# Two transformer layers: linear attention, experts, softmax attention, ternary feed-forward

A Trainium2 kernel in raw Bass, and a series of changes to it. Each change is traced through the code, then its result is given.

The kernel runs its phases one after another on a residual held in `m.x`, each phase a block in which the engines follow their own instruction streams and are ordered only by semaphores. In `softmax_maxima_and_ffn` the tensor engine interleaves three streams of matmuls: `up` and `down` of a feed-forward network with 16 hidden chunks for each of four token tiles, and `maxima`, which computes 12 blocks of attention scores per chunk. The scalar engine applies `Gelu` to each `up` bank and copies the result to fp16 in `hh`; the vector engine forms the remainder `hl` and reduces each score block to row maxima. `gelu_done`, `hi_done`, `lo_done` and `down_done` order the feed-forward buffers, and `sc_done` with `max_done` passes the score banks between the tensor and vector engines. `max_done` starts with credits, so that scores can run ahead of the reductions.

## The inputs

The reference program's inputs, by name, type and shape:

~~~text
L0_attn_x: float32 [2, 1024, 512]
L0_attn_qw: float32 [512, 512]
L0_attn_qb: float32 [512]
L0_attn_kw: float32 [512, 512]
L0_attn_kb: float32 [512]
L0_attn_vw: float32 [512, 512]
L0_attn_vb: float32 [512]
L0_attn_gw: float32 [512, 512]
L0_attn_gb: float32 [512]
L0_attn_ow: float32 [512, 512]
L0_attn_ob: float32 [512]
L0_ffn_Wr: float32 [32, 512]
L0_ffn_br: float32 [32]
L0_ffn_W1: float32 [32, 256, 512]
L0_ffn_W2: float32 [32, 512, 256]
L0_ffn_Ws1: float32 [512, 512]
L0_ffn_Ws2: float32 [512, 512]
L1_attn_wq: float32 [512, 512]
L1_attn_wk: float32 [128, 512]
L1_attn_wv: float32 [128, 512]
L1_attn_wo: float32 [512, 512]
L1_ffn_w1: float32 [2048, 512]
L1_ffn_b1: float32 [2048]
L1_ffn_w2: float32 [512, 2048]
L1_ffn_b2: float32 [512]
~~~

## The kernel

This version passes the check below. Parts that the changes do not touch are left out, as marked.

~~~python
from contextlib import ExitStack
import numpy as np
import concourse.bass as bass
from concourse import mybir
F32 = mybir.dt.float32
F16 = mybir.dt.float16
ALU = mybir.AluOpType
ACT = mybir.ActivationFunctionType
AX = mybir.AxisListType
P = 128
B, T, D = 2, 1024, 512
N = B * T
DC = D // P
TT = 512
NT = N // TT
NJ = N // P
EPS = 1e-5
E, M = 32, 256
G, KG, K = 8, 4, 6
SHARED = 2
EA = E + SHARED
EG = 2
NG = EA // EG
MC = M // P
WE = DC * M + MC * D
LO = 64
SCALE_ROUTE = 2.5
XS = 16.0
WS = 64.0
GS = 64.0
HS = 1.0 / 16.0
# ... lines 32 to 37 left out
def sum_magnitudes(dve, m, i):
# ... lines 39 to 41 left out
    dve.wait_ge(m.parts, i + 1)
    dve.tensor_reduce(m.whole[:, i:i + 1], m.part[:, :], AX.X, ALU.add).then_inc(m.summed, 1)
def layer_norm(nc, m, tag):
    ctx = ExitStack()
    with ctx:
        xc = ctx.enter_context(nc.sbuf_tensor(f"{tag}_centred", [P, NT, DC, TT], F32))
        sq = ctx.enter_context(nc.sbuf_tensor(f"{tag}_squares", [P, 2, DC, TT], F32))
        var = ctx.enter_context(nc.sbuf_tensor(f"{tag}_var", [P, 2, TT], F32))
        root = ctx.enter_context(nc.sbuf_tensor(f"{tag}_root", [P, 2, TT], F32))
        tmp = ctx.enter_context(nc.sbuf_tensor(f"{tag}_tmp", [P, 2, TT], F32))
        rstd = ctx.enter_context(nc.sbuf_tensor(f"{tag}_rstd", [P, 2, TT], F32))
# ... lines 53 to 125 left out
            def _(sp):
                sp.dma_start(m.stage[:, :].rearrange("p (c f) -> p c f", c=DC),
                             m.d["w1T"].rearrange("(c p) f -> p c f", p=P)).then_inc(m.staged, 16)
        @block.scalar
        def _(act):
            def square(t):
                act.wait_ge(centred, t + 1)
                if t >= 2:
                    act.wait_ge(var_done, t - 1)
                act.activation(sq[:, t % 2], xc[:, t], ACT.Square).then_inc(squared, 1)
            square(0)
            for t in range(NT):
                if t + 1 < NT:
                    square(t + 1)
                act.wait_ge(eps_added, t + 1)
                if t >= 2:
                    act.wait_ge(normed, 2 * (t - 2) + 1)
                act.activation(root[:, t % 2], var[:, t % 2], ACT.Sqrt).then_inc(root_done, 1)
                act.wait_ge(normed, 2 * t + 2)
                act.activation(m.xh[:, :, t * TT:(t + 1) * TT], xc[:, t], ACT.Copy).then_inc(hi_done, 1)
        @block.gpsimd
        def _(pool):
            for t in range(NT):
                pool.wait_ge(hi_done, t + 1)
                tile = m.xh[:, :, t * TT:(t + 1) * TT]
                pool.tensor_tensor(m.xl[:, :, t * TT:(t + 1) * TT], xc[:, t], tile,
                                   ALU.subtract).then_inc(lo_done, 1)
def router(nc, m):
    ctx = ExitStack()
    with ctx:
        sb = lambda name, shape, dt=F32: ctx.enter_context(nc.sbuf_tensor("rt_" + name, shape, dt))
# ... lines 157 to 180 left out
        def _(sp):
            sp.dma_start(wr[:, :, :], m.d["WrT"].rearrange("(c p) e -> p c e", p=P)).then_inc(loaded, 16)
            sp.dma_start(br[:, :], m.d["br"]).then_inc(loaded, 16)
        @block.gpsimd
        def _(pool):
            pool.memset(m.gates[:, :], 0.0).then_inc(gate_zero, 1)
            pool.memset(m.acc[:, :, :], 0.0)
        @block.scalar
        def _(act):
            act.wait_ge(loaded, 32)
            act.activation(wr_hi[:, :, :], wr[:, :, :], ACT.Copy, scale=WS).then_inc(split, 1)
            act.wait_ge(step, 1)
            act.activation(s[:, :, :], logit[:, :, :], ACT.Sigmoid).then_inc(sig, 1)
            act.wait_ge(gate_zero, 1)
            for t in range(NT):
                act.wait_ge(turned, 4 * (t + 1))
                act.activation(m.gates[0:EA, t * TT:(t + 1) * TT], m.bank[0:EA, 1 + t, :],
                               ACT.Copy).then_inc(gate_hi, 1)
        @block.tensor
        def _(pe):
            pe.wait_ge(split, 2)
            for j in range(NJ):
                for c in range(DC):
                    xh, xl = (v[:, c, j * P:(j + 1) * P] for v in (m.xh, m.xl))
                    mm = split_product(pe, m.bank[:, 0, j * E:(j + 1) * E], xh, xl, wr_hi[:, c, :],
                                       wr_lo[:, c, :], c == 0, c == DC - 1)
            mm.then_inc(logits_done, 1)
            pe.wait_ge(gate_done, 1)
            for j in range(NJ):
                pe.transpose(m.bank[0:EA, 1 + j // 4, (j % 4) * P:(j % 4 + 1) * P], gate[:, j, :],
                             m.ident[:, :]).then_inc(turned, 1)
# ... lines 212 to 273 left out
def experts(nc, m):
    UNITS = EG * MC
    STEPS = NG * NT
    PIECE = EG * WE // NT
    ctx = ExitStack()
    with ctx:
        sb = lambda name, shape, dt=F32: ctx.enter_context(nc.sbuf_tensor("ex_" + name, shape, dt))
# ... lines 281 to 301 left out
        H, GB, A = 0, 2, 4
        block = ctx.enter_context(nc.Block())
        @block.sync
        def _(sp):
            for p in range(2):
                sp.dma_start(stage[:, p, :], m.d["WE"][p]).then_inc(staged, 16)
                sp.wait_ge(staged, 16 * p + 16)
            with sp.Fori(2, NG) as p:
                sp.wait_ge(staged, 16 * p)
                sp.wait_ge(split_lo, NT * p - NT)
                sp.wait_ge(split_hi, NT * p - NT)
                sp.dma_start(stage[:, bass.ds(p % 2, 1), :],
                             m.d["WE"][bass.ds(p, 1)].rearrange("a p w -> p a w")).then_inc(staged, 16)
            sp.wait_ge(staged, 16 * NG)
        def piece(buf, n):
# ... lines 317 to 320 left out
        def _(act):
# ... lines 322 to 324 left out
            def unit(n, u):
# ... lines 326 to 334 left out
                act.wait_ge(gated, k + 1)
                act.activation(hh[:, u, :], hg[:, u % 2, :], ACT.Copy).then_inc(hi_done, 1)
            with act.Fori(0, STEPS - NT) as n:
                for u in range(UNITS):
# ... lines 339 to 345 left out
        def _(dve):
# ... lines 347 to 351 left out
            def unit(n, u):
# ... lines 353 to 358 left out
                dve.wait_ge(hi_done, k + 1)
                dve.tensor_tensor(hl[:, u, :], hg[:, u % 2, :], hh[:, u, :], ALU.subtract).then_inc(lo_done, 1)
            def split(n):
                dve.wait_ge(split_hi, n + NT + 1)
# ... lines 363 to 389 left out
        def _(pe):
            pe.sem_inc(hl_free, UNITS)
            def weights(buf, n, at, width):
                if isinstance(n, int):
                    return buf[:, n // NT % 2, at:at + width]
                return buf[:, :, :].rearrange("p a w -> p (a w)")[:, bass.ds(n // NT % 2 * (EG * WE) + at, width)]
            def up(n, u, first=False):
                e, c = u // MC, u % MC
                if not first:
                    pe.wait_ge(relu_done, n * UNITS + u - 1)
                if u == 0:
                    pe.wait_ge(split_lo, n // NT * NT + NT)
                tile = n % NT
                tok = bass.ds(tile * TT, TT)
                if c == 0:
                    sel = m.sel[:, bass.ds((n // NT * EG + e) * P, P)]
                    pe.matmul(m.bank[:, GB + e, :], sel, m.gates[:, tok], start=True, stop=True).then_inc(gate_bc, 1)
                for k in range(DC):
                    at = e * WE + k * M + c * P
                    mm = split_product(pe, m.bank[:, H + u % 2, :], weights(wh, n, at, P), weights(wl, n, at, P),
                                       m.xh[:, k, tok], m.xl[:, k, tok], k == 0, k == DC - 1)
                mm.then_inc(up_done, 1)
            def down(n, u):
                e, c = u // MC, u % MC
                pe.wait_ge(lo_done, n * UNITS + u + 1)
                for d in range(DC):
                    if u == 0:
                        pe.wait_ge(acc_free, n * DC + d + 1)
                    at = e * WE + DC * M + c * D + d * P
                    mm = split_product(pe, m.bank[:, A + d, :], weights(wh, n, at, P), weights(wl, n, at, P),
                                       hh[:, u, :], hl[:, u, :], u == 0, u == UNITS - 1)
                mm.then_inc(hl_free, 1)
# ... lines 422 to 440 left out
HALF = DK // 2
HG = P // DK
NB = T // P
TB = T // TT
AS = 4.0
def linear_attention(nc, m):
    ctx = ExitStack()
    with ctx:
        sb = lambda name, shape, dt=F32: ctx.enter_context(nc.sbuf_tensor("la_" + name, shape, dt))
        W = P + 1
        SW = P + HG
        BT = NB // TB
# ... lines 453 to 466 left out
        S = sb("S", [P, 2, DC, SW])
# ... lines 468 to 488 left out
        Q, V, NUM, QT, KV = 0, 2, 3, 5, 6
        LOADS = 3 + 1 + 1 + 2 + 1
        PIECE = 2 * D
        PIECES = DC * N // PIECE
# ... lines 493 to 498 left out
        def _(sp):
            for i, w in enumerate((m.d["g0"], m.d["q0"], m.d["k0"], m.d["v0"], m.d["o0"])):
                if i >= 2:
                    sp.wait_ge(whi, i - 1)
                    sp.wait_ge(wlo, i - 1)
                if i:
                    sp.wait_ge(w_loaded, 16 * i)
                sp.dma_start(wstage[i % 2][:, :, :], w.rearrange("(c p) n -> p c n", p=P)).then_inc(w_loaded, 16)
                if i == 0:
                    sp.dma_start(cols[:, 0, :], m.d["gbT"]).then_inc(loaded, 16)
                    sp.dma_start(cols[:, 1, :], m.d["obT"]).then_inc(loaded, 16)
                    for j, bias in enumerate((m.d["qb"], m.d["kb"], m.d["vb"])):
                        sp.dma_start(rows[:, j, :], bias.partition_broadcast(P)).then_inc(loaded, 16)
                    sp.dma_start(cos[:, :, :], m.d["cos0"]).then_inc(loaded, 16)
                    sp.dma_start(sin[:, :, :, :], m.d["sin0"]).then_inc(loaded, 16)
                    sp.dma_start(mask[:, :], m.d["block_mask"]).then_inc(loaded, 16)
            sp.wait_ge(w_loaded, 16 * 5)
# ... lines 516 to 544 left out
        def _(act):
# ... lines 546 to 557 left out
            with act.Fori(0, B) as b:
# ... lines 559 to 573 left out
                for n in range(TB * DC):
                    t, c = n // DC, n % DC
                    act.wait_ge(g_mm, b * TB * DC + n + 1)
                    act.activation(gT[:, c, t * TT:(t + 1) * TT], m.bank[:, n % 2, :], ACT.Sigmoid,
                                   bias=cols[:, 0, c:c + 1], scale=1.0 / (XS * WS)).then_inc(g_sig, 1)
                exps(0)
                for j in range(NB):
# ... lines 581 to 592 left out
        def _(dve):
# ... lines 594 to 599 left out
            with dve.Fori(0, B) as b:
# ... lines 601 to 636 left out
                def divide(j):
# ... lines 638 to 642 left out
                    dve.wait_ge(den_inv, at(j))
                    to = ao[:, :].rearrange("p (b c h e) -> p b c h e", b=2, c=2, h=HG)
                    for i in range(2):
                        ins = dve.scalar_tensor_tensor(
                            to[:, i], out[:, i, :, 0:P].rearrange("p c (h e) -> p c h e", h=HG), AS,
                            rden[:, i].unsqueeze(3).broadcast_to([P, 2, HG, DK]), ALU.mult, ALU.mult)
                    ins.then_inc(divided, 1)
# ... lines 650 to 655 left out
                def add_x(t):
                    i = b * TB + t
                    for c in range(DC):
                        tok = bass.ds(i * TT, TT)
                        dve.wait_ge(o_biased, i * DC + c + 1)
                        dve.tensor_tensor(s[:, c % 2, :], s[:, c % 2, :], m.acc[:, c, tok], ALU.mult).then_inc(o_gated, 1)
                        dve.wait_ge(o_gated, i * DC + c + 1)
                        dve.tensor_tensor(m.x[:, c, tok], m.x[:, c, tok], s[:, c % 2, :], ALU.add).then_inc(x_added, 1)
                bias_qk(0)
                bias_v(0)
                turn(0)
                map_qk(0)
                for j in range(NB):
# ... lines 669 to 678 left out
                    divide(j)
                    if j and j % BT == 0:
                        add_x(j // BT - 1)
                gate(NB - 1)
                add_x(TB - 1)
        @block.tensor
        def _(pe):
            pe.wait_ge(ones_set, 1)
            with pe.Fori(0, B) as b:
                at = lambda j: b * NB + j + 1
                def project(j, ws):
                    tok = bass.ds((b * NB + j) * P, P)
                    for w in ws:
                        if j:
                            pe.wait_ge(v_biased if w == 2 else qk_biased, at(j - 1))
                        for c in range(DC):
                            mm = split_product(pe, m.bank[:, Q + w, :], m.xh[:, c, tok], m.xl[:, c, tok],
                                               w_hi[:, 1 + w, c, :], w_lo[:, 1 + w, c, :], c == 0, c == DC - 1)
                        if w:
# ... lines 698 to 706 left out
                def outer(j, h):
# ... lines 708 to 711 left out
                    for c in range(DC):
                        mm = pe.matmul(m.bank[:, KV + c // 2, c % 2 * W:(c % 2 + 1) * W],
                                       f[lo:hi, j % 2, 1, c * P:(c + 1) * P], v[lo:hi, j % 2, c, :],
                                       start=(n == 0 and c % 2 == 0), stop=True, skip_group_check=True)
                    mm.then_inc(kv_done, 1)
                def outputs(j, h):
# ... lines 718 to 743 left out
                for n in range(TB * DC):
                    t, c = n // DC, n % DC
                    tok = bass.ds(b * T + t * TT, TT)
                    if n >= 2:
                        pe.wait_ge(g_sig, b * TB * DC + n - 1)
                    for k in range(DC):
                        mm = split_product(pe, m.bank[:, n % 2, :], w_hi[:, 0, k, c * P:(c + 1) * P],
                                           w_lo[:, 0, k, c * P:(c + 1) * P], m.xh[:, k, tok], m.xl[:, k, tok],
                                           k == 0, k == DC - 1)
                    mm.then_inc(g_mm, 1)
# ... lines 754 to 756 left out
                for j in range(NB):
# ... lines 758 to 771 left out
                    outputs(j, 1)
                    if j and j % BT == 0:
                        project_out(j // BT - 1)
                turn_outputs(NB - 1)
                project_out(TB - 1)
F = 2048
FC = F // P
TERNARY = 0.7
H1, HKV, HD = 32, 8, 16
REP = H1 // HKV
HH = HD // 2
QS = 16.0
YS = 16.0
STACK = 3 * HD
FAR = 60000.0
def project_qkv(nc, m):
    ctx = ExitStack()
    with ctx:
        sb = lambda name, shape, dt=F32: ctx.enter_context(nc.sbuf_tensor("pj_" + name, shape, dt))
        WN = D + 2 * HKV * HD
# ... lines 792 to 807 left out
        UN = NT * 3
        units = [(t, w) for t in range(NT) for w in range(3)]
        QP = 4
# ... lines 811 to 833 left out
        def _(act):
            act.wait_ge(loaded, 48)
            act.activation(w_hi[:, :, :], stage[:, :, :], ACT.Copy, scale=WS).then_inc(whi, 1)
            for n, (t, w) in enumerate(units):
                rows = P if w < 2 else P // 2
                act.wait_ge(turned, n + 1)
                if n >= 2:
                    act.wait_ge(stored[n % 2], n // 2 * 16)
                act.activation(pr[0:rows, n % 2, 0], ev[0:rows, n % 2], ACT.Copy).then_inc(hi_done, 1)
                if w == 2:
                    act.wait_ge(v_mm, t + 1)
                    if t >= 2:
                        act.wait_ge(v_stored, 16 * (t - 1))
                    act.activation(v[:, t % 2], m.bank[:, 6 + t % 2, :].rearrange("p (j e) -> p j e", e=P), ACT.Copy,
                                   scale=1.0 / (XS * WS)).then_inc(v_sb, 1)
        @block.vector
        def _(dve):
# ... lines 851 to 860 left out
            def quantise(i, k):
                size = DC * F // QP
                q = (m.w1, m.w2)[i][:, :, :].rearrange("p a b -> p (a b)")[:, k * size:(k + 1) * size]
                w = m.stage[:, k * size:(k + 1) * size]
                dve.tensor_scalar(q, w, thr[:, i, 1:2], None, ALU.is_le).then_inc(below, 1)
# ... lines 866 to 895 left out
        def _(pool):
            for n, (t, w) in enumerate(units):
                rows, b = P if w < 2 else P // 2, n % 2
                pool.wait_ge(hi_done, n + 1)
                pool.tensor_tensor(pr[0:rows, b, 1], ev[0:rows, b], pr[0:rows, b, 0], ALU.subtract).then_inc(lo_done, 1)
        @block.tensor
        def _(pe):
# ... lines 903 to 908 left out
            for n, (t, w) in enumerate(units):
# ... lines 910 to 915 left out
                for i in range(2):
                    for c in range(DC):
                        ws = slice(at + i * rows, at + (i + 1) * rows)
                        mm = split_product(pe, m.bank[0:rows, 2 * (n % 2) + i, :], w_hi[:, c, ws], w_lo[:, c, ws],
                                           m.xh[:, c, t * TT:(t + 1) * TT], m.xl[:, c, t * TT:(t + 1) * TT],
                                           c == 0, c == DC - 1)
                mm.then_inc(proj, 1)
                if w == 2:
                    if t >= 2:
                        pe.wait_ge(v_sb, t - 1)
                    for j in range(4):
                        tok = slice(t * TT + j * P, t * TT + (j + 1) * P)
                        for c in range(DC):
                            ws = slice(D + HKV * HD, WN)
                            mm = split_product(pe, m.bank[:, 6 + t % 2, j * P:(j + 1) * P], m.xh[:, c, tok], m.xl[:, c, tok],
                                               w_hi[:, c, ws], w_lo[:, c, ws], c == 0, c == DC - 1)
                    mm.then_inc(v_mm, 1)
def softmax_maxima_and_ffn(nc, m, ctx):
    keep = lambda name, shape, dt=F32: ctx.enter_context(nc.sbuf_tensor("sa_" + name, shape, dt))
    m.qs = qs = keep("qs", [P, H1, T], F16)
    m.ks = ks = keep("ks", [P, B * HKV, T], F16)
    m.mx = mx = keep("mx", [P, NB, B * H1])
    m.mx2 = mx2 = keep("mx2", [P, NB // 2, B * H1])
    m.far = far = keep("far", [P, 3, P], F16)
    MU = [(i, s) for i in range(NB) for s in range(2) if s * TT < (i + 1) * P]
    NMU = len(MU)
    GT = B * HKV // NT
    FG = FC // GT
    assert FG == REP
    with ExitStack() as own:
        sb = lambda name, shape, dt=F32: own.enter_context(nc.sbuf_tensor("tf_" + name, shape, dt))
        b1 = sb("b1", [P, FC])
        b2 = sb("b2", [P, DC])
        h = sb("h", [P, 2, TT])
        hh = sb("hh", [P, 2, TT], F16)
        hl = sb("hl", [P, 2, TT], F16)
        out = [x[:, :, :].rearrange("p a n -> p (a n)").bitcast(F32) for x in (hh, hl)]
        loaded, q_loaded, zeros_set = m.sem("tf_loaded"), m.sem("sa_q_loaded"), m.sem("sa_zeros_set")
        rest_loaded = m.sem("sa_rest_loaded")
        sc_done = m.sem("sa_sc_done")
        max_done = m.sem("sa_max_done")
        up_done, gelu_done, hi_done, lo_done = (m.sem("tf_" + n) for n in ("up_done", "gelu_done", "hi_done", "lo_done"))
        down_done, sig_done, out_done = (m.sem("tf_" + n) for n in ("down_done", "sig_done", "out_done"))
        out_stored = [m.sem(f"tf_out_stored{i}") for i in range(2)]
        UP, MAX, DOWN = 0, 2, 4
        SLOTS = ((0, 0), (1, 0), (0, 1))
        block = own.enter_context(nc.Block())
        @block.sync
        def _(sp):
            flat = lambda x: x.rearrange("p h n -> p (h n)")
            def load_q(b, a, sem):
                for slot, (qp, _) in enumerate(SLOTS):
                    for i in range(2):
                        at = 64 * b + slot * HD + i * HH
                        sp.dma_start(qs[at:at + HH, a * 16:(a + 1) * 16, :], m.q_dram[a, qp, i, :, b * T:(b + 1) * T]
                                     .rearrange("(h i) n -> i h n", i=HH)).then_inc(sem, 16)
            def load_k(b, sem):
                keys = ks[:, b * HKV:(b + 1) * HKV, :]
                for slot, (_, kp) in enumerate(SLOTS):
                    for i in range(2):
                        at = 64 * b + slot * HD + i * HH
                        sp.dma_start(keys[at:at + HH], m.k_dram[kp, i, :, b * T:(b + 1) * T]
                                     .rearrange("(h i) n -> i h n", i=HH)).then_inc(sem, 16)
                at = 64 * b + STACK
                sp.dma_start(flat(keys[at:at + 16]), m.d["units"].partition_broadcast(16)).then_inc(sem, 16)
            sp.dma_start(b1[:, :], m.d["b1T"]).then_inc(loaded, 16)
            sp.dma_start(b2[:, :], m.d["b2T"]).then_inc(loaded, 16)
            sp.dma_start(far[:, :, :], m.d["far"]).then_inc(q_loaded, 16)
            load_k(0, q_loaded)
            for b in range(B):
                load_q(b, 0, q_loaded)
                at = 64 * b + STACK
                sp.dma_start(flat(qs[at:at + 16]), m.d["zeros"].partition_broadcast(16)).then_inc(q_loaded, 16)
            for b in range(B):
                load_q(b, 1, rest_loaded)
            load_k(1, rest_loaded)
            with sp.Fori(0, NT) as t:
                for d in range(DC):
                    sp.wait_ge(out_done, t * DC + d + 1)
                    sp.dma_start(m.f_dram[bass.ds(t, 1), :, d, :].rearrange("a p n -> p (a n)"), out[d % 2]).then_inc(out_stored[d % 2], 16)
            for stored in out_stored:
                sp.wait_ge(stored, NT * DC // 2 * 16)
        FIRST, REST = 1 + 7 + B * 7, B * 6 + 7
        @block.scalar
        def _(act):
            act.wait_ge(loaded, 32)
            with act.Fori(0, NT) as t:
                for f in range(FC):
                    k = t * FC + f
                    act.wait_ge(up_done, k + 1)
                    if f >= 2:
                        act.wait_ge(lo_done, k - 1)
                    act.activation(h[:, f % 2, :], m.bank[:, UP + f % 2, :], ACT.Gelu, bias=b1[:, f:f + 1],
                                   scale=1.0 / XS).then_inc(gelu_done, 1)
                    if f >= 2:
                        act.wait_ge(down_done, k - 1)
                    act.wait_ge(gelu_done, k + 1)
                    act.activation(hh[:, f % 2, :], h[:, f % 2, :], ACT.Copy).then_inc(hi_done, 1)
                act.wait_ge(down_done, t * FC + FC)
                act.wait_ge(lo_done, t * FC + FC)
                for d in range(DC):
                    if d >= 2:
                        act.wait_ge(out_done, t * DC + d - 1)
                    act.activation(h[:, d % 2, :], m.bank[:, DOWN + d, :], ACT.Sigmoid,
                                   bias=b2[:, d:d + 1]).then_inc(sig_done, 1)
                for stored in out_stored:
                    act.wait_ge(stored, (t * DC + DC) * 8)
        @block.vector
        def _(dve):
            dve.sem_inc(max_done, 2)
            for b in range(B):
                other = 64 * (1 - b)
                dve.memset(ks[other:other + 64, b * HKV:(b + 1) * HKV, :], 0.0).then_inc(zeros_set, 1)
            dve.wait_ge(loaded, 32)
            with dve.Fori(0, NT) as t:
                for f in range(FC):
                    k = t * FC + f
                    for u, (i, s) in enumerate(MU):
                        if u == NMU // 2:
                            dve.wait_ge(hi_done, k + 1)
                            dve.tensor_tensor(hl[:, f % 2, :], h[:, f % 2, :], hh[:, f % 2, :], ALU.subtract).then_inc(lo_done, 1)
                        dve.wait_ge(sc_done, k * NMU + u + 1)
                        to = mx[:, i] if s == 0 else mx2[:, i - NB // 2]
                        n = min((i + 1) * P, (s + 1) * TT) - s * TT
                        dve.tensor_reduce(to[:, bass.ds(k, 1)], m.bank[:, MAX + u % 2, 0:n], AX.X, ALU.max).then_inc(max_done, 1)
                for d in range(DC):
                    dve.wait_ge(sig_done, t * DC + d + 1)
                    if d >= 2:
                        dve.wait_ge(out_stored[d % 2], (t * DC + d // 2 * 2) * 8)
                    dve.scalar_tensor_tensor(out[d % 2], m.bank[:, DOWN + d, :], b2[:, d:d + 1],
                                             h[:, d % 2, :], ALU.add, ALU.mult).then_inc(out_done, 1)
        @block.tensor
        def _(pe):
            pe.wait_ge(zeros_set, B)
            pe.wait_ge(q_loaded, FIRST * 16)
            def up(t, f, c):
                if c == 0 and f >= 2:
                    pe.wait_ge(gelu_done, t * FC + f - 1)
                tok = bass.ds(t * TT, TT)
                w = m.w1[:, c, f * P:(f + 1) * P]
                pe.matmul(m.bank[:, UP + f % 2, :], w, m.xh[:, c, tok], start=(c == 0), stop=False)
                mm = pe.matmul(m.bank[:, UP + f % 2, :], w, m.xl[:, c, tok], start=False, stop=(c == DC - 1))
                if c == DC - 1:
                    mm.then_inc(up_done, 1)
            def down(t, f, d):
                if d == 0:
                    pe.wait_ge(lo_done, t * FC + f + 1)
                w = m.w2[:, f, d * P:(d + 1) * P]
                pe.matmul(m.bank[:, DOWN + d, :], w, hh[:, f % 2, :], start=(f == 0), stop=False)
                mm = pe.matmul(m.bank[:, DOWN + d, :], w, hl[:, f % 2, :], start=False, stop=(f == FC - 1))
                if d == DC - 1:
                    mm.then_inc(down_done, 1)
            def maxima(t, f, u):
                k = t * FC + f
                i, s = MU[u]
                pe.wait_ge(max_done, k * NMU + u + 1)
                q = qs[:, bass.ds(k % H1, 1), i * P:(i + 1) * P].squeeze(1)
                keys = lambda lo, hi: ks[:, bass.ds(t * GT + f // FG, 1), lo:hi].squeeze(1)
                base, end = s * TT, min((i + 1) * P, (s + 1) * TT)
                to = m.bank[:, MAX + u % 2, :]
                if end == (i + 1) * P:
                    end -= P
                    d = to[:, end - base:end - base + P]
                    pe.matmul(d, far[:, 0, :], far[:, 1, :], start=True, stop=False)
                    mm = pe.matmul(d, q, keys(end, end + P), start=False, stop=True)
                if end > base:
                    mm = pe.matmul(to[:, 0:end - base], q, keys(base, end), start=True, stop=True)
                mm.then_inc(sc_done, 1)
            with pe.Fori(0, NT) as t:
                for f in range(2):
                    for c in range(DC):
                        up(t, f, c)
                for f in range(FC):
                    for u in range(NMU):
                        maxima(t, f, u)
                        if u < DC and f + 2 < FC:
                            up(t, f + 2, u)
                        if NMU - DC <= u:
                            down(t, f, u - (NMU - DC))
                    if f == 0:
                        pe.wait_ge(rest_loaded, REST * 16)
                pe.wait_ge(out_done, t * DC + DC)
def softmax_weights(nc, m):
    ctx = ExitStack()
    with ctx:
        sb = lambda name, shape, dt=F32: ctx.enter_context(nc.sbuf_tensor("sw_" + name, shape, dt))
        qs, mx, far = m.qs, m.mx, m.far
        vg = sb("vg", [P, NB, 2 * HD])
        ob = sb("ob", [P, 2, TT])
        rec = sb("rec", [P, 2, 4, REP])
        pexp = m.w1[:, :, :].rearrange("p c f -> p (c f)").bitcast(F32).rearrange("p (a r n) -> p a r n", a=2, r=REP)
        places = m.w2[:, :, :].rearrange("p c d -> p (c d)")
        half = FC * D // 2
        mh = places[0:H1, 0:half].rearrange("p (b a n) -> p b a n", b=B, a=2)
        v = places[:, half:2 * half].bitcast(F32).rearrange("p (j h e) -> p j h e", j=NJ, h=HKV)
        v_loaded, ones_set = m.sem("sw_v_loaded"), m.sem("sw_ones_set")
        max_joined, turned, mhi, mlo = (m.sem("sw_" + n) for n in ("max_joined", "turned", "mhi", "mlo"))
        m_stored, m_loaded = m.sem("sw_m_stored"), m.sem("sw_m_loaded")
        st_done = m.sem("sw_st_done")
        exp_done = m.sem("sw_exp_done")
        pv_done = m.sem("sw_pv_done")
        out_free = m.sem("sw_out_free")
        vg_done, ob_done, ob_turned = m.sem("sw_vg_done"), m.sem("sw_ob_done"), m.sem("sw_ob_turned")
        rec_done = m.sem("sw_rec_done")
        WU = [(th, i) for th in range(2) for i in range(NB) if i * P < (th + 1) * TT]
        NWU = len(WU)
        RING, OUT = 3, 6
        AHEAD = 3
        block = ctx.enter_context(nc.Block())
        @block.sync
        def _(sp):
            for j in range(NJ):
                sp.dma_start(v[:, j], m.v_dram[j].rearrange("p (h e) -> p h e", e=HD)).then_inc(v_loaded, 16)
            for b in range(B):
                sp.wait_ge(mlo, 2 * b + 2)
                sp.dma_start(m.m_dram[b].rearrange("a h n -> h a n"), mh[:, b]).then_inc(m_stored, 16)
                sp.wait_ge(m_stored, 16 * b + 16)
                at = 64 * b + STACK
                sp.dma_start(qs[at:at + 2, :, :], m.m_dram[b]).then_inc(m_loaded, 16)
        @block.gpsimd
        def _(pool):
            pool.memset(vg[:, :, HD:2 * HD], 1.0).then_inc(ones_set, 1)
            pool.wait_ge(v_loaded, NJ * 16)
            for b in range(B):
                with pool.Fori(0, HKV) as g:
                    G = b * HKV + g
                    pool.wait_ge(pv_done, G * NWU + 2)
                    pool.tensor_copy(vg[:, :, 0:HD], v[:, b * NB:(b + 1) * NB, bass.ds(g, 1), :].squeeze(2)).then_inc(vg_done, 1)
        @block.tensor
        def _(pe):
            pe.wait_ge(ones_set, 1)
            def scores(b, g, n):
                th, i = WU[n]
                k = m.ks[:, bass.ds(b * HKV + g, 1), i * P:(i + 1) * P].squeeze(1)
                base, lo = th * TT, max(i * P, th * TT)
                for slot in range(2):
                    part = 2 * n + slot
                    pe.wait_ge(exp_done, (b * HKV + g) * 2 * NWU + part + 1)
                    for h in range(2):
                        q = lambda lo, hi: qs[:, bass.ds(g * REP + 2 * slot + h, 1), lo:hi].squeeze(1)
                        out, at = m.bank[:, part % RING * 2 + h, :], lo
                        if i * P >= base:
                            d = out[:, lo - base:lo - base + P]
                            pe.matmul(d, far[:, 0, :], far[:, 2, :], start=True, stop=False)
                            mm = pe.matmul(d, k, q(lo, lo + P), start=False, stop=True)
                            at += P
                        if at < base + TT:
                            mm = pe.matmul(out[:, at - base:TT], k, q(at, base + TT), start=True, stop=True)
                    mm.then_inc(st_done, 1)
            def values(b, g, n):
                th, i = WU[n]
                G = b * HKV + g
                if n == 0:
                    pe.wait_ge(vg_done, G + 1)
                if i == 0:
                    pe.wait_ge(out_free, 2 * G + th + 1)
                pe.wait_ge(exp_done, G * (2 * NWU) + 2 * n + 2 + RING)
                at = max(i * P - th * TT, 0)
                last = i == (th + 1) * 4 - 1
                for r in range(REP):
# ... lines 1176 to 1178 left out
            def turn(b, g, th):
# ... lines 1180 to 1182 left out
                mm.then_inc(ob_turned, 1)
            def steps(b, g, ns, last=False):
                for n in ns:
                    if n + 1 < NWU:
# ... lines 1187 to 1210 left out
        def _(act):
            for b in range(B):
                act.wait_ge(turned, b + 1)
                for i in range(2):
                    act.activation(mh[:, b, 0, i * TT:(i + 1) * TT], m.bank[0:H1, 2 * b + i, :], ACT.Copy,
                                   scale=-1.0 / QS).then_inc(mhi, 1)
            for b in range(B):
                with act.Fori(0, HKV) as g:
                    for n, (th, i) in enumerate(WU):
                        G = b * HKV + g
                        at = max(i * P - th * TT, 0)
                        for slot in range(2):
                            part = 2 * n + slot
                            act.wait_ge(st_done, G * (2 * NWU) + part + 1)
                            act.wait_ge(pv_done, G * NWU + n + 1)
                            act.activation(pexp[:, n % 2, 2 * slot:2 * slot + 2, at:TT],
                                           m.bank[:, part % RING * 2:part % RING * 2 + 2, at:TT], ACT.Exp,
                                           scale=1.0 / (QS * QS * HD ** 0.5)).then_inc(exp_done, 1)
        @block.vector
        def _(dve):
            dve.sem_inc(out_free, 2)
            dve.sem_inc(exp_done, RING)
            dve.sem_inc(pv_done, 2)
            late = mx[:, NB // 2:NB]
            dve.tensor_tensor(late, late, m.mx2[:, :, :], ALU.max).then_inc(max_joined, 1)
            for b in range(B):
                for i in range(2):
# ... lines 1238 to 1240 left out
            for b in range(B):
                with dve.Fori(0, HKV) as g:
                    for th in range(2):
                        G = b * HKV + g
# ... lines 1245 to 1250 left out
                        dve.wait_ge(rec_done, n)
                        y = m.y[:, b * NB + th * 4:b * NB + th * 4 + 4, bass.ds(g * REP * HD, REP * HD)]
                        dve.tensor_tensor(y.rearrange("p j (r e) -> p j r e", e=HD), o[:, :, :, 0:HD],
                                          rec[:, th].unsqueeze(3).broadcast_to([P, 4, REP, HD]), ALU.mult).then_inc(out_free, 1)
def project_out(nc, m):
    ctx = ExitStack()
    with ctx:
        sb = lambda name, shape, dt=F32: ctx.enter_context(nc.sbuf_tensor("po_" + name, shape, dt))
# ... lines 1259 to 1271 left out
        def _(sp):
            sp.dma_start(stage[:, :, :], m.d["woT"].rearrange("(c p) n -> p c n", p=P)).then_inc(loaded, 16)
            for t in range(NT):
                sp.dma_start(gate[:, t], m.f_dram[t]).then_inc(gate_loaded[t], 16)
            for t in range(NT):
                sp.wait_ge(added, DC * (t + 1))
                tok = slice(t * TT, (t + 1) * TT)
                sp.dma_start(m.outT[:, tok].rearrange("(c p) n -> p c n", p=P), m.x[:, :, tok]).then_inc(stored, 16)
            sp.wait_ge(stored, NT * 16)
        @block.scalar
        def _(act):
            act.wait_ge(loaded, 16)
            act.activation(w_hi[:, :, :], stage[:, :, :], ACT.Copy, scale=WS).then_inc(whi, 1)
            for t in range(NT):
                for c in range(DC):
                    act.wait_ge(turned, t * DC + c + 1)
                    if t:
                        act.wait_ge(o_mm, t * DC)
                    act.activation(yh[:, c, :], m.bank[:, c, :], ACT.Copy, scale=YS).then_inc(hi_done, 1)
        @block.vector
        def _(dve):
            dve.wait_ge(whi, 1)
            dve.scalar_tensor_tensor(w_lo[:, :, :], stage[:, :, :], WS, w_hi[:, :, :], ALU.mult,
                                     ALU.subtract).then_inc(wlo, 1)
            for t in range(NT):
                for c in range(DC):
                    dve.wait_ge(hi_done, t * DC + c + 1)
                    dve.scalar_tensor_tensor(yl[:, c, :], m.bank[:, c, :], YS, yh[:, c, :], ALU.mult,
                                             ALU.subtract).then_inc(lo_done, 1)
                dve.wait_ge(gate_loaded[t], 16)
                for c in range(DC):
                    n = t * DC + c
                    dve.wait_ge(o_mm, n + 1)
                    tok = slice(t * TT, (t + 1) * TT)
                    dve.scalar_tensor_tensor(s[:, c % 2, :], m.bank[:, 4 + c, :], 1.0 / (YS * WS), gate[:, t, c, :],
                                             ALU.mult, ALU.mult).then_inc(scaled, 1)
                    dve.wait_ge(scaled, n + 1)
                    dve.tensor_tensor(m.x[:, c, tok], m.x[:, c, tok], s[:, c % 2, :], ALU.add).then_inc(added, 1)
        @block.tensor
        def _(pe):
            pe.wait_ge(wlo, 1)
            for t in range(NT):
                for c in range(DC):
                    if t:
                        pe.wait_ge(lo_done, DC * (t - 1) + c + 1)
                    for j in range(4):
                        mm = pe.transpose(m.bank[:, c, j * P:(j + 1) * P], m.y[:, t * 4 + j, c * P:(c + 1) * P],
                                          m.ident[:, :])
                    mm.then_inc(turned, 1)
                pe.wait_ge(lo_done, DC * (t + 1))
                for c in range(DC):
                    if t:
                        pe.wait_ge(scaled, DC * (t - 1) + c + 1)
                    for k in range(DC):
                        mm = split_product(pe, m.bank[:, 4 + c, :], w_hi[:, k, c * P:(c + 1) * P],
                                           w_lo[:, k, c * P:(c + 1) * P], yh[:, k, :], yl[:, k, :], k == 0, k == DC - 1)
                    mm.then_inc(o_mm, 1)
def program(nc, d, outT):
    m = Shared()
    m.d, m.outT = d, outT
    with ExitStack() as ctx:
        def sb(name, shape, dt=F32, on=ctx):
            return on.enter_context(nc.sbuf_tensor("m_" + name, shape, dt))
        m.sem = lambda name: ctx.enter_context(nc.semaphore(name))
        m.bank = ctx.enter_context(nc.psum_tensor("bank", [P, 8, TT], F32))
        m.q_dram = nc.dram_tensor("q_scratch", (2, 2, 2, P, N), F16, kind="Internal").ap()
        m.k_dram = nc.dram_tensor("k_scratch", (2, 2, HKV * HH, N), F16, kind="Internal").ap()
        m.v_dram = nc.dram_tensor("v_scratch", (NJ, P, HKV * HD), F32, kind="Internal").ap()
        m.f_dram = nc.dram_tensor("f_scratch", (NT, P, DC, TT), F32, kind="Internal").ap()
        m.m_dram = nc.dram_tensor("m_scratch", (B, 2, H1, T), F16, kind="Internal").ap()
        m.x = sb("x", [P, DC, N])
        m.y = sb("y", [P, NJ, D])
        pair = m.y[:, :, :].rearrange("p j d -> p (j d)").bitcast(F16).rearrange("p (a c n) -> p a c n", a=2, c=DC)
        m.xh, m.xl = pair[:, 0], pair[:, 1]
        m.ident = sb("ident", [P, P])
        m.mean_ones = sb("mean_ones", [P, P])
# ... lines 1348 to 1350 left out
        with ExitStack() as first:
            m.acc = sb("acc", [P, DC, N], F32, first)
            with ExitStack() as routed:
                m.gates = sb("gates", [P, N], F16, routed)
                m.sel = sb("sel", [P, EA * P], F16, routed)
                with nc.Block() as block:
                    @block.sync
                    def _(sp):
                        for t in range(NT):
                            tok = slice(t * TT, (t + 1) * TT)
                            sp.dma_start(m.x[:, :, tok], d["xT"].rearrange("(c p) n -> p c n", p=P)[:, :, tok]).then_inc(m.x_loaded[t], 16)
                            if t == 0:
                                sp.dma_start(m.ident[:, :], d["ident"]).then_inc(m.const_loaded, 16)
                                sp.dma_start(m.mean_ones[:, :], d["mean_ones"]).then_inc(m.const_loaded, 16)
                                sp.dma_start(m.sel[:, :], d["sel"]).then_inc(m.const_loaded, 16)
# ... lines 1366 to 1369 left out
        with ExitStack() as late:
            m.w1 = sb("w1", [P, DC, F], F16, late)
            m.w2 = sb("w2", [P, FC, D], F16, late)
            m.staged, m.parts, m.summed = m.sem("staged"), m.sem("parts"), m.sem("summed")
            with ExitStack() as staged:
# ... lines 1375 to 1382 left out
def constants():
# ... lines 1384 to 1399 left out
    c["cos1"] = np.tile((np.cos(ang).astype(f) * scale).T, (P // HH, 1))
    c["sin1"] = np.tile((np.sin(ang).astype(f) * scale).T, (P // HH, 1))
# ... lines 1402 to 1409 left out
def layouts(i):
    t = {"xT": i["L0_attn_x"].reshape(N, D).T, "WrT": i["L0_ffn_Wr"].T,
         "br": np.broadcast_to(i["L0_ffn_br"], (P, E))}
    up = np.concatenate([i["L0_ffn_W1"], i["L0_ffn_Ws1"].reshape(SHARED, M, D)]).transpose(0, 2, 1)
    down = np.concatenate([i["L0_ffn_W2"].transpose(0, 2, 1), i["L0_ffn_Ws2"].T.reshape(SHARED, M, D)])
    up = up.reshape(NG, EG, DC, P, M).transpose(0, 3, 1, 2, 4).reshape(NG, P, EG, DC * M)
# ... lines 1416 to 1430 left out
def kernel(**inputs):
# ... lines 1432 to 1436 left out
    d = {
        k[3:]: nc.dram_tensor(k, v.shape, mybir.dt.from_np(v.dtype), kind="ExternalInput").ap()
        for k, v in arrays.items()}
    outT = nc.dram_tensor("outT", (D, N), F32, kind="ExternalOutput").ap()
# ... lines 1441 to 1444 left out
~~~

## The check

Each version is built for the chip and then run in the instruction-level simulator with its race detector on. The run must end, and the outputs must be finite and agree with the reference within bounds. A version can fail by a data race (a PSUM bank conflict among them), a semaphore race, a deadlock, NaN or inf, wrong values, a read of memory that it has not written, or a refusal by the build. The simulator fills memory that was never written with NaN and refuses most reads of bytes that still belong to an earlier tile.

## Change 1, to the kernel above

~~~diff
--- before.py
+++ after.py
@@ -957,7 +957,7 @@
         up_done, gelu_done, hi_done, lo_done = (m.sem("tf_" + n) for n in ("up_done", "gelu_done", "hi_done", "lo_done"))
         down_done, sig_done, out_done = (m.sem("tf_" + n) for n in ("down_done", "sig_done", "out_done"))
         out_stored = [m.sem(f"tf_out_stored{i}") for i in range(2)]
-        UP, MAX, DOWN = 0, 2, 4
+        UP, MAX, DOWN, RING = 0, 1, 4, 3
         SLOTS = ((0, 0), (1, 0), (0, 1))
         block = own.enter_context(nc.Block())
         @block.sync
@@ -1005,7 +1005,7 @@
                     act.wait_ge(up_done, k + 1)
                     if f >= 2:
                         act.wait_ge(lo_done, k - 1)
-                    act.activation(h[:, f % 2, :], m.bank[:, UP + f % 2, :], ACT.Gelu, bias=b1[:, f:f + 1],
+                    act.activation(h[:, f % 2, :], m.bank[:, UP, :], ACT.Gelu, bias=b1[:, f:f + 1],
                                    scale=1.0 / XS).then_inc(gelu_done, 1)
                     if f >= 2:
                         act.wait_ge(down_done, k - 1)
@@ -1022,7 +1022,7 @@
                     act.wait_ge(stored, (t * DC + DC) * 8)
         @block.vector
         def _(dve):
-            dve.sem_inc(max_done, 2)
+            dve.sem_inc(max_done, RING)
             for b in range(B):
                 other = 64 * (1 - b)
                 dve.memset(ks[other:other + 64, b * HKV:(b + 1) * HKV, :], 0.0).then_inc(zeros_set, 1)
@@ -1031,13 +1031,13 @@
                 for f in range(FC):
                     k = t * FC + f
                     for u, (i, s) in enumerate(MU):
-                        if u == NMU // 2:
+                        if u == 2:
                             dve.wait_ge(hi_done, k + 1)
                             dve.tensor_tensor(hl[:, f % 2, :], h[:, f % 2, :], hh[:, f % 2, :], ALU.subtract).then_inc(lo_done, 1)
                         dve.wait_ge(sc_done, k * NMU + u + 1)
                         to = mx[:, i] if s == 0 else mx2[:, i - NB // 2]
                         n = min((i + 1) * P, (s + 1) * TT) - s * TT
-                        dve.tensor_reduce(to[:, bass.ds(k, 1)], m.bank[:, MAX + u % 2, 0:n], AX.X, ALU.max).then_inc(max_done, 1)
+                        dve.tensor_reduce(to[:, bass.ds(k, 1)], m.bank[:, MAX + u % RING, 0:n], AX.X, ALU.max).then_inc(max_done, 1)
                 for d in range(DC):
                     dve.wait_ge(sig_done, t * DC + d + 1)
                     if d >= 2:
@@ -1048,22 +1048,22 @@
         def _(pe):
             pe.wait_ge(zeros_set, B)
             pe.wait_ge(q_loaded, FIRST * 16)
-            def up(t, f, c):
-                if c == 0 and f >= 2:
-                    pe.wait_ge(gelu_done, t * FC + f - 1)
-                tok = bass.ds(t * TT, TT)
-                w = m.w1[:, c, f * P:(f + 1) * P]
-                pe.matmul(m.bank[:, UP + f % 2, :], w, m.xh[:, c, tok], start=(c == 0), stop=False)
-                mm = pe.matmul(m.bank[:, UP + f % 2, :], w, m.xl[:, c, tok], start=False, stop=(c == DC - 1))
-                if c == DC - 1:
+            def up(t, f, i):
+                k = t * FC + f
+                if i == 0 and f:
+                    pe.wait_ge(gelu_done, k)
+                c = i // 2
+                mm = pe.matmul(m.bank[:, UP, :], m.w1[:, c, f * P:(f + 1) * P],
+                               (m.xh, m.xl)[i % 2][:, c, bass.ds(t * TT, TT)], start=(i == 0), stop=(i == 2 * DC - 1))
+                if i == 2 * DC - 1:
                     mm.then_inc(up_done, 1)
-            def down(t, f, d):
-                if d == 0:
+            def down(t, f, i):
+                if i == 0:
                     pe.wait_ge(lo_done, t * FC + f + 1)
-                w = m.w2[:, f, d * P:(d + 1) * P]
-                pe.matmul(m.bank[:, DOWN + d, :], w, hh[:, f % 2, :], start=(f == 0), stop=False)
-                mm = pe.matmul(m.bank[:, DOWN + d, :], w, hl[:, f % 2, :], start=False, stop=(f == FC - 1))
-                if d == DC - 1:
+                d = i // 2
+                mm = pe.matmul(m.bank[:, DOWN + d, :], m.w2[:, f, d * P:(d + 1) * P], (hh, hl)[i % 2][:, f % 2, :],
+                               start=(f == 0 and i % 2 == 0), stop=(f == FC - 1 and i % 2 == 1))
+                if i == 2 * DC - 1:
                     mm.then_inc(down_done, 1)
             def maxima(t, f, u):
                 k = t * FC + f
@@ -1072,7 +1072,7 @@
                 q = qs[:, bass.ds(k % H1, 1), i * P:(i + 1) * P].squeeze(1)
                 keys = lambda lo, hi: ks[:, bass.ds(t * GT + f // FG, 1), lo:hi].squeeze(1)
                 base, end = s * TT, min((i + 1) * P, (s + 1) * TT)
-                to = m.bank[:, MAX + u % 2, :]
+                to = m.bank[:, MAX + u % RING, :]
                 if end == (i + 1) * P:
                     end -= P
                     d = to[:, end - base:end - base + P]
@@ -1083,15 +1083,16 @@
                 mm.then_inc(sc_done, 1)
             with pe.Fori(0, NT) as t:
                 for f in range(2):
-                    for c in range(DC):
-                        up(t, f, c)
+                    for i in range(2 * DC):
+                        up(t, f, i)
                 for f in range(FC):
                     for u in range(NMU):
                         maxima(t, f, u)
-                        if u < DC and f + 2 < FC:
-                            up(t, f + 2, u)
-                        if NMU - DC <= u:
-                            down(t, f, u - (NMU - DC))
+                        for i in range(u * 4 * DC // NMU, (u + 1) * 4 * DC // NMU):
+                            if i >= 2 * DC:
+                                down(t, f, i - 2 * DC)
+                            elif f + 2 < FC:
+                                up(t, f + 2, i)
                     if f == 0:
                         pe.wait_ge(rest_loaded, REST * 16)
                 pe.wait_ge(out_done, t * DC + DC)
~~~

The change gives `up` one PSUM bank, gives `maxima` a ring of three, moves the `hl` subtraction to `u == 2`, and spreads single `up` and `down` matmuls across the `maxima` units. Two things are to be checked: whether `up` starts on bank `UP` only after the previous `Gelu` has read it, and whether `max_done` protects each `MAX` bank until its reduction ends, across `f` included.

`up` opens with `if i == 0 and f:` and `pe.wait_ge(gelu_done, k)`, where `k = t * FC + f`. That count takes in the `Gelu` of chunk `k - 1`, the last reader of bank 0. For `f == 0` of a later `t`, the tensor engine has passed `pe.wait_ge(out_done, t * DC + DC)`; those outputs need `sig_done`, and the Sigmoids follow all 16 Gelus on the scalar engine through `act.wait_ge(lo_done, t * FC + FC)`. So bank 0 is rewritten only after its reader. The wait itself ends, because the `Gelu` of `f + 1` needs `lo_done` of `f - 1` and `down_done` of `f - 2`, both from finished trips.

`NMU` is 12; number the units g = 12k + u. `pe.wait_ge(max_done, k * NMU + u + 1)` asks for g + 1, of which three are credits, so reductions 0 to g - 3 have ended. The bank is 1 + u % 3, and 3 divides 12, so across `f` and `t` its previous reader is exactly g - 3. Banks 1 to 3 touch neither bank 0 nor `DOWN` at 4 to 7.

Verdict: it passes the check.

Result: the version passed the check.

## Change 2, to the kernel above

~~~diff
--- before.py
+++ after.py
@@ -957,7 +957,7 @@
         up_done, gelu_done, hi_done, lo_done = (m.sem("tf_" + n) for n in ("up_done", "gelu_done", "hi_done", "lo_done"))
         down_done, sig_done, out_done = (m.sem("tf_" + n) for n in ("down_done", "sig_done", "out_done"))
         out_stored = [m.sem(f"tf_out_stored{i}") for i in range(2)]
-        UP, MAX, DOWN = 0, 2, 4
+        UP, MAX, DOWN, RING = 0, 1, 4, 3
         SLOTS = ((0, 0), (1, 0), (0, 1))
         block = own.enter_context(nc.Block())
         @block.sync
~~~

The change sets `MAX` to bank 1 instead of bank 2 and defines `RING`, leaving all the indexing expressions as they were. Two things are to be checked: whether the banks `DOWN + d` stay apart from those that `maxima` writes, and whether the banks `UP + f % 2` and `MAX + u % 2` are disjoint, given that `up` waits on `gelu_done` and `maxima` on `max_done`.

`DOWN + d` covers banks 4 to 7, and `MAX + u % 2` now covers banks 1 and 2. Those two sets stay apart, so the `down` sums are untouched by the scores.

`UP + f % 2` covers banks 0 and 1, so bank 1 belongs both to `up` of odd `f` and to `maxima` of even `u`. The tensor engine first issues `up` for f = 0 and f = 1, the second into bank 1, ending with an increment of `up_done`. Then comes `maxima(t, 0, 0)`. At t = 0 its wait asks `max_done` for 1, and `dve.sem_inc(max_done, 2)` already gave 2, so it writes bank 1 at once. The tensor engine's only wait on `gelu_done` is `pe.wait_ge(gelu_done, t * FC + f - 1)` in `up` for f >= 2, which is issued after this unit.

The scalar engine's `Gelu` for f = 1 waits only for `up_done` of 2, then reads all 512 columns of bank 1. Nothing orders it against the score matmuls of u = 0. They collide in the bank, and the first 128 columns of the `up` sums are overwritten by scores.

Verdict: it fails with a data race.

Result: the version failed with a data race.

~~~text
PsumBankConflict: PSUM bank conflict (core 0): Activation READ(bank) and the earlier PE WRITE(bank) both use PSUM bank 1, partitions 0-31, and nothing orders them: the earlier instruction is PE instruction #8780 and engine Activation is only synchronized with PE instructions through #8778. Two engines may not access one 2048-byte PSUM bank within the same 32-partition quadrant at the same time, reads included and whether or not their bytes overlap (here partitions 0-127 on PE and 0-127 on Activation): the bank is one single-ported RAM per partition and the hardware does not arbitrate. On trn2 the NEFF runs to completion and NRT reports TRAINIUM_NC_ERROR_TYPE_PSUM_COLLISION (NRT_EXEC_COMPLETED_WITH_ERR, code 1004), a colliding read can return corrupted data and a colliding Activation or DVE write is mostly dropped; measured for every pairing of a PE write, an Activation read or write and a DVE read or write in one block, clean across quadrants and across banks. Order the two with a semaphore wait, or put them on different banks. (neuron-cc's scheduler fences such pairs, in a pass concourse does not run; Tile serializes the accesses to each PSUM bank.)
[cut]
~~~

## Change 3, on top of change 1

~~~diff
--- before.py
+++ after.py
@@ -1022,7 +1022,7 @@
                     act.wait_ge(stored, (t * DC + DC) * 8)
         @block.vector
         def _(dve):
-            dve.sem_inc(max_done, RING)
+            dve.sem_inc(max_done, 2)
             for b in range(B):
                 other = 64 * (1 - b)
                 dve.memset(ks[other:other + 64, b * HKV:(b + 1) * HKV, :], 0.0).then_inc(zeros_set, 1)
~~~

The change lowers the initial increment of `max_done` from `RING` to 2, while the score banks still rotate over three. Two things are to be checked: whether each `maxima` wait on `max_done` implies that the bank it writes has been reduced, and whether the tensor and vector engines can always advance with two credits, the waits on `hi_done` and `lo_done` included.

With two credits, the wait `pe.wait_ge(max_done, k * NMU + u + 1)` for unit g = 12k + u needs g - 1 finished reductions, numbers 0 to g - 2. The unit writes bank 1 + u % 3, and since 12 is a multiple of 3 the last unit in that bank was g - 3, across `f` as well. Reduction g - 3 lies inside the finished range, so the bank is free with one reduction to spare.

For progress, unit g needs reduction g - 2, and that reduction needs `sc_done` of unit g - 2, already issued. The extra stop is at `u == 2`, where the vector engine waits on `hi_done` of the chunk. The scalar engine reaches that copy with `up` of `f`, `lo_done` of `f - 2` and `down_done` of `f - 2`, all from earlier trips or the prologue. `down` starts at u = 6 and waits on `lo_done`, which of its chunk's reductions needs only 0 and 1. `up` for `f + 2` waits on the `Gelu` of `f + 1`, which needs `lo_done` of `f - 1`. No wait looks forward, so both engines advance.

Verdict: it passes the check.

Result: the version passed the check.
